# A change to a kernel

A Trainium2 kernel in raw Bass. Each change is traced through the code before it is run; then its result is given, and at the end why.

## The inputs

The reference program's inputs, by name, type and shape:

~~~text
x: float32 [8, 56, 128]
ctx_1024: float32 [8, 1500, 128]
mask_1x1xSxS2_ik1: int32 [1, 1, 56, 1500]
L0_xattn_Wq: float32 [128, 128]
L0_xattn_bq: float32 [128]
L0_xattn_Wk: float32 [128, 128]
L0_xattn_bk: float32 [128]
L0_xattn_Wv: float32 [128, 128]
L0_xattn_bv: float32 [128]
L0_xattn_Wo: float32 [128, 128]
L0_xattn_bo: float32 [128]
L0_ffn_wf: float32 [128, 128]
L0_ffn_uf: float32 [128, 128]
L0_ffn_bf: float32 [128]
L0_ffn_wi: float32 [128, 128]
L0_ffn_ui: float32 [128, 128]
L0_ffn_bi: float32 [128]
L0_ffn_wc: float32 [128, 128]
L0_ffn_uc: float32 [128, 128]
L0_ffn_bc: float32 [128]
L0_ffn_wo: float32 [128, 128]
L0_ffn_uo: float32 [128, 128]
L0_ffn_bo: float32 [128]
L0_ffn_in_c: float32 [128]
L1_xattn_w_q: float32 [128, 128]
L1_xattn_w_k: float32 [128, 128]
L1_xattn_w_v: float32 [128, 128]
L1_xattn_w_o: float32 [128, 128]
L1_xattn_b_o: float32 [128]
L1_ffn_Wg: float32 [128, 8]
L1_ffn_bg: float32 [8]
L1_ffn_W1: float32 [8, 128, 512]
L1_ffn_b1: float32 [8, 512]
L1_ffn_W2: float32 [8, 512, 128]
L1_ffn_b2: float32 [8, 128]
L2_xattn_Wq: float32 [128, 128]
L2_xattn_Wk: float32 [128, 128]
L2_ffn_task_ids: int32 [4]
L2_ffn_gw1: float32 [128, 256]
L2_ffn_gb1: float32 [256]
L2_ffn_gw2: float32 [256, 8]
L2_ffn_gb2: float32 [8]
L2_ffn_We1: float32 [8, 128, 256]
L2_ffn_be1: float32 [8, 256]
L2_ffn_We2: float32 [8, 256, 128]
L2_ffn_be2: float32 [8, 128]
L2_ffn_Ws1: float32 [128, 256]
L2_ffn_bs1: float32 [256]
L2_ffn_Ws2: float32 [256, 128]
L2_ffn_bs2: float32 [128]
L3_xattn_ln1_w: float32 [128]
L3_xattn_ln1_b: float32 [128]
L3_xattn_ln2_w: float32 [128]
L3_xattn_ln2_b: float32 [128]
L3_xattn_Wq: float32 [128, 1024]
L3_xattn_Wkv: float32 [128, 2048]
L3_xattn_Wo: float32 [1024, 128]
L3_ffn_W: float32 [128, 128]
L3_ffn_b: float32 [128]
L3_ffn_lora_down: float32 [4, 100]
L3_ffn_lora_up: float32 [50, 4]
L3_ffn_down_aux: float32 [100, 128]
L3_ffn_up_aux: float32 [128, 50]
~~~

## The kernel

This version passes the check below. Parts that the changes do not touch are left out, as marked.

~~~python
from contextlib import ExitStack
import concourse.bass as bass
from concourse import mybir
F32 = mybir.dt.float32
BF16 = mybir.dt.bfloat16
I32 = mybir.dt.int32
U32 = mybir.dt.uint32
ALU = mybir.AluOpType
ACT = mybir.ActivationFunctionType
X_AX = mybir.AxisListType.X
NB, NQ, D = 8, 56, 128
T = NB * NQ
NK = 1500
CH, CK = 12, 125
NH, DH = 16, 8
# ... lines 16 to 20 left out
NEXP = 8
# ... lines 22 to 24 left out
SCALES = [1.0, 8.0 ** -0.5, 8.0 ** -0.5, 0.125]
PRIME = 1
UNIT = 8 * NQ
PAIR = 2 * NQ
VW = 1 + 2 * DH
BELOW = -3.0e38
WEIGHED = 4
# ... lines 32 to 35 left out
HW = 1 + DH
SPAN = 4
FIRST = [128 * t // NQ for t in range(NT)]
HEADS = [(128 * t + 127) // NQ + 1 - FIRST[t] for t in range(NT)]
GRP = 4
QUAD = 32
RING = 4
TILES_B = PAIRS
# ... lines 44 to 50 left out
class Items:
# ... lines 52 to 69 left out
    def at(self, b, j, half):
# ... lines 71 to 78 left out
            return len(self.prep)
        return self.number(b - 1, ("kt", 2)) + 1
def plan():
    return (("xt", 0), ("xt", 1), ("xt", 2), ("xt", 3)), CH + 1
UNITS = 2 * NB
# ... lines 84 to 90 stand in the diff
    return len(late) + chunks + 2 * chunks + len(late)
class Count:
    def __init__(self, base):
        self.base, self.k = base, 0
    def mark(self, ins):
# ... lines 96 to 108 stand in the diff
    return [(e, k) for e in range(NEXP + which) for k in range(blocks_per(which))]
def blocks_per(which):
    return (FF1, FF2)[which] // 128
def megakernel(nc, A, scratch, out):
    ctx = ExitStack()
    with ctx:
        def sb(name, shape, dt=F32):
            return ctx.enter_context(nc.sbuf_tensor(name, shape, dt))
        sems = {}
        def S(name):
            if name not in sems:
                sems[name] = ctx.enter_context(nc.semaphore(name))
            return sems[name]
# ... lines 122 to 126 left out
        ones = sb("ones", [128, 128])
# ... lines 128 to 138 left out
        COLS = ["bq0", "bq1", "bq2", "bk0", "bk1", "bk2", "bv", "bf", "bi", "bc", "in_c", "w1", "b1", "w2", "b2"]
        col = sb("col", [D, len(COLS)])
        colat = {n: col[:, i:i + 1] for i, n in enumerate(COLS)}
# ... lines 142 to 145 left out
        SUB = sb("SUB", [128, 3, T])
# ... lines 147 to 162 left out
        w1B = sb("w1B", [128, D])
        b1B = sb("b1B", [128, D])
# ... lines 165 to 172 left out
        NAT = sb("NAT", [CK, CH, D])
        CT = sb("CT", [D, NK])
        KTT = sb("KTT", [D, 2, NK3])
        KT = KTT[:, 0, :]
        VV = sb("VV", [128, 2, (CH + 1) * PAIRS * VW])
        VP = VV[:, :, 0:CH * PAIRS * VW].rearrange("p b (c j w) -> p b c j w", c=CH, j=PAIRS)
        V3 = VV[:, :, 0:(CH + 1) * D].rearrange("p b (c d) -> p b c d", d=D)
        ACC = sb("ACC", [128, 2, 2, UNIT])
        QT = ACC[:, :, :, :].rearrange("p a b n -> p (a b n)")[:, 0:ROLLS * T].rearrange("p (n t) -> p n t", n=ROLLS)
        QB = sb("QB", [D, NH, HQ])
        QP = sb("QP", [D, 2, NH * NQ])
        ST = sb("ST", [128, 2, (CH + 1) * UNIT])
        SU = ST[:, :, :].rearrange("p u (c n) -> p u c n", n=UNIT)
# ... lines 186 to 190 left out
        PT = flat[:, 5 * NK:5 * NK + 2 * CH * 128].rearrange("p (r c n) -> p r c n", r=2, c=CH)
        RP = flat[:, 0:RING * NK].rearrange("p (r n) -> p r n", r=RING)
        PR = flat[:, RING * NK:RING * NK + 2 * CH * PAIR].rearrange("p (r c n) -> p r c n", r=2, c=CH)
        SPARE = RING * NK + 2 * CH * PAIR
        NATS = [NAT[:, :, :], flat[0:CK, SPARE:SPARE + CH * D].rearrange("p (c d) -> p c d", c=CH)]
# ... lines 196 to 198 left out
        MM = sb("MM", [PAIR, NK], BF16)
        none = sb("none", [PAIR, 1])
        hm4 = sb("hm4", [D, 4])
        stack = sb("stack", [128, QUAD])
        stack2 = sb("stack2", [128, SPAN * HW])
# ... lines 204 to 212 stand in the diff
        rdp = sb("rdp", [PAIR, PAIRS])
        rdv = sb("rdv", [PAIR, PAIRS, 2])
        ZU = sb("ZU", [PAIR, PAIRS, 2, DH])
        ZS = sb("ZS", [128, 2, 128])
        Z2 = ZS[:, :, :].rearrange("p a n -> p (a n)")[:, 0:NT * SPAN * DH]
        ZT = ZS[:, 1, :]
        cstat = sb("cstat", [CK, CH, 6])
        cmv = sb("cmv", [CK, NB * CH, 2])
        cmvb = sb("cmvb", [CK, CH, 2])
        crs = sb("crs", [CK, NB * CH])
# ... lines 223 to 261 left out
        PS = ctx.enter_context(nc.psum_tensor("PS", [128, 4, 512], F32))
        TR = ctx.enter_context(nc.psum_tensor("TR", [128, 2, 512], F32))
# ... lines 264 to 268 left out
        def rolled(w, n):
            at = (D - QUAD * n) % D
# ... lines 271 to 275 left out
        def stand(eng, sem, value):
            eng.wait_ge(sem, value)
            eng.sem_inc(S("turns"), 1)
        block = ctx.enter_context(nc.Block())
        @block.sync
        def _(sp):
# ... lines 282 to 291 left out
            def context(b, into, signal):
                sp.dma_start(into, A["ctx_1024"][bass.ds(b, 1), :, :].rearrange(
                    "a (p c) d -> p (a c) d", c=CH)).then_inc(S(signal), 16)
# ... lines 295 to 323 left out
            sp.wait_ge(S("nat_used0"), NB + PRIME)
# ... lines 325 to 339 left out
            sp.wait_ge(S("nat_used2"), NB + PRIME)
# ... lines 341 to 349 left out
        def _(pool):
            n = [0]
            def link(ins):
                n[0] += 1
                ins.then_inc(S("pool_step"), 1)
                pool.wait_ge(S("pool_step"), n[0])
            for name in ("nat_used0", "nat_used2", "v3_ready", "xt_made", "k_ps2", "w3_turned", "w3_folded", "scores_out",
                         "tail2", "tr_used2", "p_ready2", "tail0", "tail1", "tail3"):
                pool.sem_inc(S(name), PRIME)
            pool.sem_inc(S("ct_saved"), 16)
# ... lines 360 to 367 stand in the diff
            link(pool.memset(hmask[:, :], 1.0))
            link(pool.affine_select(out=ident[:, :], in_=ident[:, :], compare_op=ALU.not_equal, fill=1.0,
                                    base=0, pattern=[[-1, 128]], channel_multiplier=1))
# ... lines 371 to 376 stand in the diff
                                        base=-QUAD * i, pattern=[[-1, QUAD]], channel_multiplier=1))
            link(pool.memset(stack2[:, :], 0.0))
            for i in range(2):
                link(pool.affine_select(out=stack2[:, :], in_=stack2[:, :], compare_op=ALU.not_equal, fill=1.0,
                                        base=-2 * QUAD * i, pattern=[[-1, SPAN * HW]], channel_multiplier=1))
            for m, w, k in ((hmask, DH, NH), (pm, NQ, 2)):
                link(pool.affine_select(out=m[:, :], in_=m[:, :], compare_op=ALU.is_ge, fill=0.0,
                                        base=0, pattern=[[-w, k]], channel_multiplier=1))
                link(pool.affine_select(out=m[:, :], in_=m[:, :], compare_op=ALU.is_ge, fill=0.0,
                                        base=w - 1, pattern=[[w, k]], channel_multiplier=-1))
# ... lines 387 to 389 left out
            def queries(layer):
                def build(b, par):
                    pool.tensor_tensor(
# ... lines 393 to 396 left out
                        ALU.mult).then_inc(S(f"q_made{layer}"), 1)
# ... lines 398 to 422 left out
            for t in range(NT):
                link(pool.affine_select(out=own[:, t, :], in_=own[:, t, :], compare_op=ALU.is_ge, fill=0.0,
                                        base=128 * t - NQ * FIRST[t], pattern=[[-NQ, SPAN]], channel_multiplier=1))
                link(pool.affine_select(out=own[:, t, :], in_=own[:, t, :], compare_op=ALU.is_ge, fill=0.0,
                                        base=NQ * FIRST[t] - 128 * t + NQ - 1, pattern=[[NQ, SPAN]],
                                        channel_multiplier=-1))
            for k in range(-1, 3):
                link(pool.affine_select(out=same[:, :], in_=same[:, :], compare_op=ALU.not_equal, fill=1.0,
                                        base=-NQ * k, pattern=[[-1, 2 * NQ]], channel_multiplier=1))
            link(pool.memset(m8[:, TOPK:TOPK + 1], -LOWEST))
            link(pool.memset(esel[:, :, :], 0.0))
            link(pool.affine_select(out=esel[:, :, :], in_=esel[:, :, :], compare_op=ALU.not_equal, fill=1.0,
                                    base=0, pattern=[[-1, NEXP], [0, 128]], channel_multiplier=1))
# ... lines 436 to 466 left out
            def top_queries(i, k):
# ... lines 468 to 470 left out
                pool.tensor_tensor(
# ... lines 472 to 474 left out
                    ALU.mult).then_inc(S("qb_ready2"), 1)
            def weights(i, k):
# ... lines 477 to 483 left out
                pool.tensor_tensor(P[:, k % 2, :], P[:, k % 2, :], E[:, :], ALU.mult).then_inc(S("p_ready2"), 1)
# ... lines 485 to 499 left out
            pool.wait_ge(S("moe_done"), 2)
            pool.wait_ge(S("w_l3s"), 16 * 4)
            pool.wait_ge(S("xn_ready"), 8)
            link(pool.tensor_tensor(LN_[:, :, :], XN2[:, :, :],
# ... lines 504 to 510 stand in the diff
                if not isinstance(b, int):
                    stand(pool, S("weighed3"), 2 * b - 3 + WEIGHED)
# ... lines 513 to 563 stand in the diff
                pe.wait_ge(S("xn_ready"), k + 1)
                for b in range(NB):
                    mm = pe.transpose(PM[:, b * NQ:(b + 1) * NQ], src[:, b, :], ident[0:NQ, 0:NQ])
                mm.then_inc(S("xnt_ps"), 1)
                pe.wait_ge(S("xnt_ready"), k + 1)
            def rows_pe(layer):
# ... lines 570 to 572 left out
                def prepare(o, b, par, turn_, what, after):
# ... lines 574 to 592 left out
                    elif kind == "zt":
                        pe.wait_ge(S(f"out_made{layer}"), b)
# ... lines 595 to 608 left out
                def scores(i, k):
# ... lines 610 to 615 left out
                    for n in range(ROLLS):
                        rows_ = slice(QUAD * ((j // 2 + n) % 4), QUAD * ((j // 2 + n) % 4) + QUAD)
                        at = n * 4 * NQ + (j % 2) * PAIR
# ... lines 619 to 659 left out
                def step(i, k):
                    g = 2 * TILES_B * i + k
                    first = isinstance(g, int) and g == 0
# ... lines 663 to 682 left out
                with pe.Fori(0, NB // 2 - 1) as i:
                    for k in range(TILES_B, 3 * TILES_B):
                        step(i, k)
                end = NB // 2 - 1
                for k in range(TILES_B, 2 * TILES_B):
                    step(end, k)
# ... lines 689 to 693 left out
                pe.wait_ge(S(f"tail{layer}"), NB + PRIME)
            def unit_pe():
                late, chunks = plan()
                made, used = S("bank_made3"), S("bank_used3")
                out_made = S("out_made3")
                def size(c):
# ... lines 700 to 713 stand in the diff
                def score(ring, c, par, half):
                    o = bank(ring)[0:size(c), 0:UNIT]
                    pe.matmul(o, KTT[:, par, c * CK:c * CK + size(c)], QP[:, par, half * UNIT:(half + 1) * UNIT],
                              start=True, stop=True).then_inc(made, 1)
                def maxima_turn(u, up):
                    pe.wait_ge(S("chunk_max3"), u + 1)
                    for i in range(4):
                        mm = pe.transpose(TR[0:PAIR, 0, i * CK:(i + 1) * CK],
                                          ACC[0:CK, up, 0, i * PAIR:(i + 1) * PAIR], ident[0:CK, 0:CK])
                    mm.then_inc(S("max_turned3"), 1)
                def maxima_spread(u):
                    pe.wait_ge(S("diag_made3"), u + 1)
                    pe.matmul(TR[0:CK, 1, 0:UNIT], ones[0:PAIR, 0:CK], DG[:, :, :], start=True, stop=True)\
                      .then_inc(S("max_spread3"), 1)
                def weigh(u, b, up, par, p):
# ... lines 729 to 750 stand in the diff
                    for h in range(NH):
                        mm = pe.matmul(y, O3[:, h, :], M3[:, h, :], start=(h == 0), stop=(h == NH - 1))
                    mm.then_inc(S("y_ready3"), 1)
                def first_scores_wait(done, b):
                    pe.wait_ge(used, done)
                    pe.wait_ge(S("v3_ready"), 4 * b + 2 + PRIME)
                def slot(ring, i, s):
                    u, b, bn, bp = 4 * i + s, 2 * i + s // 2, 2 * i + (s + 1) // 2, 2 * i + (s - 1) // 2
                    first, last = isinstance(u, int) and u == 0, isinstance(u, int) and u == UNITS - 1
                    drain = isinstance(u, int) and u == UNITS
                    complete = s % 2 == 1 and not (isinstance(u, int) and u < 3)
                    def part(p):
                        if not first:
                            weigh(u - 1, bp, (s - 1) % 2, ((s - 1) // 2) % 2, p)
# ... lines 765 to 774 stand in the diff
                        scores(0)
                        scores(1)
# ... lines 777 to 798 stand in the diff
                    scores(9)
                    for c in range(10, chunks):
                        scores(c)
# ... lines 802 to 808 stand in the diff
                first_scores_wait(ring.k, 0)
                for c in range(chunks):
                    score(ring, c, 0, 0)
                slot(ring, 0, 0)
                slot(ring, 0, 1)
                n0, turn = ring.k, per_turn()
                assert n0 == ahead()
                with pe.Fori(0, NB // 2 - 1) as i:
# ... lines 817 to 819 left out
                    assert ring.k == turn
# ... lines 821 to 823 left out
                pe.wait_ge(S("tail3"), NB + PRIME)
            def top_pe():
                def turn_weights(b):
                    pe.wait_ge(S("w3_in"), 32 * (b + 1))
                    if not (isinstance(b, int) and b == 0):
                        pe.wait_ge(S("tail2"), b + PRIME)
# ... lines 830 to 843 left out
                def keys(i, kb, n):
# ... lines 845 to 851 left out
                    if n == 0 and not (isinstance(b, int) and b < 3):
                        pe.wait_ge(S("tail2"), b - 2 + PRIME)
# ... lines 854 to 866 left out
                def weigh(i, k):
                    g, b, j = 2 * NT * i + k, 2 * i + k // NT, k % NT
                    def turn(r):
                        n = 3 * g + r
                        if not (isinstance(n, int) and n < 2):
                            pe.wait_ge(S("tr_used2"), n - 1 + PRIME)
# ... lines 873 to 876 left out
                    def gather(r):
# ... lines 878 to 881 left out
                        pe.wait_ge(S("tr_used2"), 3 * g + r + 1 + PRIME)
                        for m, c in enumerate(groups(CH)[r]):
                            at = wide * m % 128
# ... lines 885 to 888 left out
                    if j == 0:
                        pe.wait_ge(S("nat_used2"), b + 1 + PRIME)
                    pe.wait_ge(S("p_ready2"), g + 1 + PRIME)
# ... lines 892 to 899 left out
                def add_groups(i, k):
# ... lines 901 to 904 left out
                    w, at = HEADS[j] * HW, 256 + j * SPAN * HW
                    pe.matmul(PM[:, at:at + w], OU2, (stack2 if HEADS[j] > 3 else stack)[:, 0:w],
                              start=True, stop=True).then_inc(S("added2"), 1)
                def add_heads(b):
                    pe.wait_ge(S("z_ready2"), b + 1)
                    pe.wait_ge(S("k_ready2"), 3 * (b + 3) if not isinstance(b, int) else 3 * min(b + 3, NB))
                    for t in range(NT):
                        at, cols = -128 * t % NQ, DH * FIRST[t]
# ... lines 913 to 1085 left out
        def _(act):
            def std_act(k):
                act.wait_ge(S("var_ready"), k + 1)
                act.activation(std[:, :], mv[:, :, 1], ACT.Sqrt, bias=epst[0:NQ, :]).then_inc(S("std_ready"), 1)
            def ln_act(k, dst=None, w=1.0, bias=0.0):
                std_act(k)
                act.wait_ge(S("xnt_ps"), k + 1)
                act.activation((XNT if dst is None else dst)[:, :], PM[:, 0:T], ACT.Identity,
                               bias=bias, scale=w).then_inc(S("xnt_ready"), 1)
            def q_act(layer):
                act.wait_ge(S("q_ps"), layer + 1)
                for n in range(ROLLS if layer < 2 else 1):
                    ins = act.activation(QT[:, n, :], PS[:, n, 0:T], ACT.Identity,
                                         bias=colat[f"bq{n}"] if layer == 0 else 0.0)
                ins.then_inc(S("q_ready"), 1)
            def rows_act(layer):
                items = Items(layer)
                out_of = S(f"prep_out{layer}")
                def evacuate(o, b, par, what, number):
# ... lines 1105 to 1112 left out
                    if kind == "ct":
                        act.activation(CT[:, n * 500:(n + 1) * 500], o[:, 0:500], ACT.Copy).then_inc(out_of, 1)
# ... lines 1115 to 1117 left out
                    elif kind == "kt":
                        act.activation(KTT[:, par, n * 500:(n + 1) * 500], o[:, 0:500], ACT.Identity,
                                       bias=colat[f"bk{n}"] if layer == 0 else 0.0).then_inc(out_of, 1)
                    elif kind == "v":
                        act.activation(VP[0:CK, par, 3 * n:3 * n + 3, :, 1:VW],
                                       o[0:CK, 0:3 * D].rearrange("p (c j w) -> p c j w", c=3, w=2 * DH),
                                       ACT.Copy).then_inc(out_of, 1)
# ... lines 1125 to 1127 left out
                    else:
                        act.activation(ZT[:, 0:PAIR], o[:, 0:PAIR], ACT.Copy).then_inc(out_of, 1)
# ... lines 1130 to 1134 left out
                def exps(i, k):
                    g = 2 * TILES_B * i + k
                    act.wait_ge(S(f"taken{layer}"), g + 1)
                    act.activation(RP[0:PAIR, k % RING, :], RP[0:PAIR, k % RING, :], ACT.Exp, scale=-1.0,
                                   bias=least_r[:, k % RING:k % RING + 1]).then_inc(S(f"p_made{layer}"), 1)
                def columns(i, k, r):
# ... lines 1141 to 1144 left out
                    act.activation(PR[0:CK, k % 2, 4 * r:4 * r + 4, :], TR[0:CK, (k + r) % 2, 0:4 * PAIR],
                                   ACT.Copy).then_inc(S(f"outer_out{layer}"), 1)
                def raw_out(i, k):
# ... lines 1148 to 1151 left out
                    act.activation(OU[:, :], PO[:, 0:PAIR], ACT.Copy).then_inc(S(f"raw_out{layer}"), 1)
                def step(i, k):
# ... lines 1154 to 1168 left out
                with act.Fori(0, NB // 2 - 1) as i:
                    for k in range(TILES_B, 3 * TILES_B):
                        step(i, k)
                end = NB // 2 - 1
                for k in range(TILES_B, 2 * TILES_B):
                    step(end, k)
                raw_out(end, 2 * TILES_B - 1)
                evacuate(PS[:, 3, :], NB, 0, ("zt", 0), items.before(NB - 1) + len(FINISH))
            def unit_act():
                late, chunks = plan()
                made, used = S("bank_made3"), S("bank_used3")
                def size(c):
                    return CK if c < CH else NQ
                def bank(ring):
                    r, n = ring.next()
                    act.wait_ge(made, n)
                    return PS[:, r, :]
# ... lines 1186 to 1193 stand in the diff
                    o = bank(ring)
                    act.activation(SU[0:size(c), vp, c, :], o[0:size(c), 0:UNIT], ACT.Copy).then_inc(used, 1)
                def exps(u, up, p):
                    act.wait_ge(S("shifted3"), 3 * u + p + 1)
                    w = SU[0:CK, up, 4 * p:4 * p + 4, :]
                    ins = act.activation(w, w, ACT.Exp, scale=SCALES[3])
                    if p == 2:
                        w = SU[0:NQ, up, CH, :]
                        ins = act.activation(w, w, ACT.Exp, scale=SCALES[3])
                    ins.then_inc(S("exp_made3"), 1)
                def slot(ring, i, s):
# ... lines 1205 to 1227 stand in the diff
                prepare(ring, 0, 0)
                for c in range(chunks):
                    copy_out(ring, c, 0)
                slot(ring, 0, 0)
                slot(ring, 0, 1)
                n0, turn = ring.k, per_turn()
                assert n0 == ahead()
# ... lines 1235 to 1241 left out
            def top_act():
                def keys_out(i, kb, n):
                    b = 2 * i + kb
                    act.wait_ge(S("k_ps2"), 3 * b + n + 1 + PRIME)
                    act.activation(KTT[:, kb % 2, n * 500:(n + 1) * 500], PS[:, 3, 0:500], ACT.Copy)\
                       .then_inc(S("k_ready2"), 1)
                def folded_out(b):
                    act.wait_ge(S("w3_folded"), b + 1 + PRIME)
# ... lines 1250 to 1252 left out
                def scores_out(i, k):
# ... lines 1254 to 1258 left out
                    act.activation(SC[:, k % 2, :], PS[:, 0:3, 0:500], ACT.Copy).then_inc(S("scores_out"), 1)
                def values_in(b):
                    act.wait_ge(S("nat_in2"), 16 * (b + 1))
                    act.activation(VN[:, :, :, 1:HW], NAT[:, :, :].rearrange("p c (h w) -> p c h w", h=NH),
                                   ACT.Copy).then_inc(S("nat_used2"), 1)
                def exps(i, k):
                    g = 2 * NT * i + k
                    act.wait_ge(S("max_ready2"), g + 1)
                    act.wait_ge(S("p_ready2"), g + PRIME)
                    act.activation(E[:, :], SC[:, k % 2, :], ACT.Exp, bias=nb[:, k % 2:k % 2 + 1],
                                   scale=SCALES[2]).then_inc(S("e_ready"), 1)
                def tile_out(i, k):
# ... lines 1271 to 1274 left out
                    act.activation(OU2, PO[:, 0:128], ACT.Copy).then_inc(S("tile_out2"), 1)
                def heads_out(b):
                    act.wait_ge(S("added2"), NT * (b + 1))
                    act.activation(OR[:, :], PM[:, 256:256 + NT * SPAN * HW], ACT.Copy).then_inc(S("raw_out2"), 1)
                def step(i, k):
                    g, b, j = 2 * NT * i + k, 2 * i + k // NT, k % NT
                    last = isinstance(b, int) and b == NB - 1
# ... lines 1282 to 1290 left out
                    for r in range(3):
                        act.wait_ge(S("tr_ready2"), 3 * g + r + 1 + TR_PRIME)
                        act.activation(PT[0:CK, k % 2, 4 * r:4 * r + 4, :], TR[0:CK, (k + r) % 2, 0:4 * 128],
                                       ACT.Copy).then_inc(S("tr_used2"), 1)
# ... lines 1295 to 1298 left out
                    if j == NT - 1:
                        act.wait_ge(S("w3_turned"), b + 1 + PRIME)
                        act.activation(W3T[:, :, :], PS[:, 3, 0:3 * D], ACT.Copy).then_inc(S("w3_out"), 1)
# ... lines 1302 to 1399 left out
        def _(dve):
            n = [0]
            chain = Count.sem = S("dve_step")
            def link(ins):
                n[0] += 1
                ins.then_inc(chain, 1)
                dve.wait_ge(chain, n[0])
# ... lines 1407 to 1421 left out
            def rows_dve(layer):
# ... lines 1423 to 1430 left out
                def statistics(cnt, b, last):
                    stand(dve, chain, cnt.mark(last))
                    for c in range(CH):
                        ins = dve.bn_aggr(cmvb[:, c, :], cstat[:, c, :])
# ... lines 1435 to 1455 left out
                def evacuate(b, par, what, number):
                    kind, n = what
                    at = slice(n * 500, (n + 1) * 500)
# ... lines 1459 to 1463 left out
                    if kind == "ct":
                        dve.tensor_copy(CT[:, at], PS[:, 3, 0:500]).then_inc(S(f"prep_out{layer}"), 1)
                        if n == 2:
                            dve.wait_ge(S(f"prep_out{layer}"), number + 1)
                            dve.sem_inc(S("ct_made"), 1)
# ... lines 1469 to 1471 left out
                    else:
                        dve.tensor_copy(KTT[:, par, at], PS[:, 3, 0:500]).then_inc(S(f"prep_out{layer}"), 1)
# ... lines 1474 to 1480 left out
                def output(cnt, b):
                    dve.wait_ge(S(f"added{layer}"), TILES_B * (b + 1))
                    ov = PM[0:PAIR, 0:PAIRS * VW].rearrange("p (j w) -> p j w", w=VW)
                    dve.wait_ge(chain, cnt.mark(dve.reciprocal(
                        rdp[:, :].rearrange("p (j a) -> p j a", a=1), ov[:, :, 0:1])))
                    dve.wait_ge(chain, cnt.mark(dve.tensor_tensor(
                        rdv[:, :, :], rdp[:, :].rearrange("p (j a) -> p j a", a=1).to_broadcast([PAIR, PAIRS, 2]),
                        pm[:, :].rearrange("p (a h) -> p a h", a=1).to_broadcast([PAIR, PAIRS, 2]), ALU.mult)))
                    dve.tensor_tensor(ZU[:, :, :, :],
                                      ov[:, :, 1:VW].rearrange("p j (h d) -> p j h d", d=DH),
                                      rdv[:, :, :].rearrange("p j (h a) -> p j h a", a=1)
                                      .to_broadcast([PAIR, PAIRS, 2, DH]), ALU.mult)\
                       .then_inc(S(f"out_made{layer}"), 1)
                def add(b, number):
                    dve.wait_ge(S(f"prep_made{layer}"), number + 1)
                    xb = X[:, bass.ds(b, 1), :].rearrange("p a d -> p (a d)")
                    dve.tensor_tensor(xb, PS[0:NQ, 3, 0:D], xb, ALU.add).then_inc(S(f"prep_out{layer}"), 1)
                def step(cnt, i, k):
# ... lines 1499 to 1507 left out
                    if layer == 0 and more and 2 <= j < 6:
                        last = gather_in(i + (k // TILES_B + 1) // 2, (k // TILES_B + 1) % 2, range(3 * (j - 2), 3 * (j - 1)))
# ... lines 1510 to 1518 left out
                base = n[0] + cnt.k
                with dve.Fori(0, NB // 2 - 1) as i:
                    cnt = Count(i * marks + base)
                    for k in range(TILES_B, 3 * TILES_B):
                        step(cnt, i, k)
                    assert cnt.k == marks, (layer, cnt.k)
                end = NB // 2 - 1
                cnt = Count(end * marks + base)
                for k in range(TILES_B, 2 * TILES_B):
                    step(cnt, end, k)
                output(cnt, NB - 1)
                add(NB - 1, items.before(NB - 1) + len(FINISH) + 1)
                n[0] = end * marks + base + cnt.k
                dve.wait_ge(S(f"prep_out{layer}"), items.before(NB - 1) + 2 * len(FINISH))
                dve.nop().then_inc(S(f"tail{layer}"), NB)
                dve.wait_ge(S(f"tail{layer}"), NB + PRIME)
                dve.wait_ge(chain, n[0])
            def unit_dve():
# ... lines 1537 to 1570 stand in the diff
                    dve.tensor_tensor(DG[:, :, :],
                                      ident[0:PAIR, 0:PAIR].rearrange("p (a n) -> p a n", a=1)
                                      .to_broadcast([PAIR, 4, PAIR]),
                                      values[:, :].rearrange("p (j a) -> p j a", a=1).to_broadcast([PAIR, 4, PAIR]),
                                      ALU.mult).then_inc(S(name), 1)
                def column_max(cnt, u):
                    dve.wait_ge(S("max_turned3"), u + 1)
                    dve.wait_ge(chain, cnt.mark(dve.tensor_reduce(
                        rmx[:, :], TR[0:PAIR, 0, 0:4 * CK].rearrange("p (j k) -> p j k", j=4), X_AX, ALU.max)))
                    diagonal(rmx, "diag_made3")
                def shift(u, up, p):
                    if p == 0:
                        dve.wait_ge(S("max_spread3"), u + 1)
                    w = SU[0:CK, up, 4 * p:4 * p + 4, :]
                    ins = dve.tensor_tensor(w, w, TR[0:CK, 1, 0:UNIT].rearrange("p (a n) -> p a n", a=1)
                                            .to_broadcast([CK, 4, UNIT]), ALU.subtract)
                    if p == 2:
# ... lines 1588 to 1601 stand in the diff
                    dve.wait_ge(S("y_ready3"), b + 1)
                    xb = X[:, bass.ds(b, 1), :].rearrange("p a d -> p (a d)")
                    dve.tensor_tensor(xb, TR[0:NQ, 0, 128:256], xb, ALU.add).then_inc(S("tail3"), 1)
                def slot(cnt, ring, i, s):
                    u, b = 4 * i + s, 2 * i + s // 2
                    first, last = isinstance(u, int) and u == 0, isinstance(u, int) and u == UNITS - 1
                    drain = isinstance(u, int) and u == UNITS
                    complete = s % 2 == 1 and not (isinstance(u, int) and u < 3)
                    prep = not (isinstance(b, int) and b >= NB - 1)
                    running = {}
# ... lines 1612 to 1647 stand in the diff
                join_max(0, running)
                slot(cnt, ring, 0, 0)
                slot(cnt, ring, 0, 1)
                base, n0, turn = n[0] + cnt.k, ahead(), per_turn()
                assert prep0 + ring.k == n0
                with dve.Fori(0, NB // 2 - 1) as i:
                    cnt, ring = Count(i * MARKS + base), Ring(i * turn + n0, 0)
                    for s in range(2, 6):
                        slot(cnt, ring, i, s)
                    assert cnt.k == MARKS, cnt.k
                last_turn = NB // 2 - 1
                cnt, ring = Count(last_turn * MARKS + base), Ring(last_turn * turn + n0, 0)
# ... lines 1660 to 1662 left out
                dve.wait_ge(S("tail3"), NB + PRIME)
                dve.wait_ge(chain, n[0])
            def top_dve():
                marks = 2 * (13 * NT + 2)
                def tile(i, k, base, tail=False):
                    g, b, j = 2 * NT * i + k, 2 * i + k // NT, k % NT
                    done = [0]
                    at = k % 2
# ... lines 1671 to 1673 left out
                    def mark(ins):
                        done[0] += 1
                        ins.then_inc(chain, 1)
                        return base + done[0]
# ... lines 1678 to 1683 left out
                    def sums():
                        dve.wait_ge(S("raw_out2"), b)
                        mark(recip_sums())
# ... lines 1687 to 1693 left out
                    dve.wait_ge(S("scores_out"), g + 1 + PRIME)
# ... lines 1695 to 1700 left out
                    dve.wait_ge(chain, da)
# ... lines 1702 to 1714 left out
                    dve.wait_ge(chain, da)
                    fewest = mark(dve.tensor_tensor(least[:, :], m8[:, TOPK - 1:TOPK // 2 - 2:-1],
                                                    m8[:, TOPK:TOPK + 1 + TOPK // 2], ALU.min))
                    dve.wait_ge(chain, fewest)
# ... lines 1719 to 1729 left out
                def heads():
                    dve.tensor_tensor(
# ... lines 1732 to 1734 left out
                        ALU.mult).then_inc(S("z_ready2"), 1)
                def add(b):
                    dve.wait_ge(S("y_ready2"), b + 1)
                    xb = X[:, bass.ds(b, 1), :].rearrange("p a d -> p (a d)")
                    dve.tensor_tensor(xb, PS[0:NQ, 3, 0:D], xb, ALU.add).then_inc(S("tail2"), 1)
                for k in range(NT):
                    n[0] += tile(0, k, n[0])
                base = n[0]
# ... lines 1743 to 1863 left out
~~~

## The check

Each version is built for the chip and then run in the instruction-level simulator with its race detector on. The run must end, and the outputs must be finite and agree with the reference within bounds. A version can fail by a data race, a semaphore race, a deadlock, NaN or inf, wrong values, a read of memory that it has not written, or a refusal by the build. The simulator fills memory that was never written with NaN and refuses most reads of bytes that still belong to an earlier tile.

## Change 1, to the kernel above

~~~diff
--- before.py
+++ after.py
@@ -84,7 +84,7 @@
 def per_turn():
     late, chunks = plan()
     n = 4 * chunks + 2 * len(late)
-    assert n % 4 == 0
+    assert n % 3 == 0
     return n
 def ahead():
     late, chunks = plan()
@@ -96,13 +96,13 @@
         self.k += 1
         ins.then_inc(self.sem, 1)
         return self.base + self.k
-MARKS = 52
+MARKS = 36
 class Ring:
     def __init__(self, base, skip):
-        self.base, self.skip, self.k = base, skip % 4, 0
+        self.base, self.skip, self.k = base, skip % 3, 0
     def next(self):
         self.k += 1
-        return (self.skip + self.k - 1) % 4, self.base + self.k
+        return (self.skip + self.k - 1) % 3, self.base + self.k
 def groups(chunks):
     return [list(range(g, min(g + GRP, chunks))) for g in range(0, chunks, GRP)]
 def moe_blocks(which):
@@ -204,9 +204,9 @@
         least_r = sb("least_r", [PAIR, RING])
         rmx = sb("rmx", [PAIR, 4])
         DG = sb("DG", [PAIR, 4, PAIR])
-        PSUMS = SUB[0:CK, 0:2, :]
-        SUMS = SUB[0:CK, 2, :]
+        pick = sb("pick", [128, 128])
         RB = XNT[:, :]
+        SB = SUB[:, 2, :]
         O3 = QB[:, :, 0:NQ]
         pm = sb("pm", [PAIR, 2])
         rdu = sb("rdu", [PAIR, 4])
@@ -360,8 +360,8 @@
             pool.sem_inc(S("pv_ready2"), PV_PRIME)
             pool.sem_inc(S("tr_ready2"), TR_PRIME)
             pool.sem_inc(S("weighed3"), WEIGHED)
-            pool.sem_inc(S("out_made3"), PRIME)
-            pool.sem_inc(S("sums_turned3"), PRIME)
+            pool.sem_inc(S("out_made3"), 2 * PRIME)
+            pool.sem_inc(S("sums_out3"), PRIME)
             link(pool.memset(ident[:, :], 0.0))
             link(pool.memset(ones[:, :], 1.0))
             link(pool.memset(epst[:, :], EPS))
@@ -371,6 +371,10 @@
             link(pool.memset(pm[:, :], 1.0))
             link(pool.memset(VP[:, :, :, :, 0:1], 1.0))
             link(pool.memset(none[:, :], 0.0))
+            link(pool.memset(pick[:, :], 0.0))
+            for i in range(4):
+                link(pool.affine_select(out=pick[:, :], in_=pick[:, :], compare_op=ALU.not_equal, fill=1.0,
+                                        base=-QUAD * i, pattern=[[0, 128]], channel_multiplier=1))
             link(pool.memset(stack[:, :], 0.0))
             for i in range(4):
                 link(pool.affine_select(out=stack[:, :], in_=stack[:, :], compare_op=ALU.not_equal, fill=1.0,
@@ -504,7 +508,6 @@
                                     w2B[:, :].rearrange("p (a d) -> p a d", a=1).to_broadcast([NQ, NB, D]), ALU.mult))
             link(pool.tensor_tensor(LN_[:, :, :], LN_[:, :, :],
                                     b2B[:, :].rearrange("p (a d) -> p a d", a=1).to_broadcast([NQ, NB, D]), ALU.add))
-            base = n[0]
             pool.wait_ge(S("lat_t"), 1)
             pool.wait_ge(S("q3_ready"), NH)
             def keys_queries(b, par):
@@ -513,51 +516,17 @@
                 pool.tensor_copy(KTT[:, par, NK:NK3], LT[:, bass.ds(b * NQ, NQ)]).then_inc(S("v3_ready"), 1)
                 pool.tensor_copy(QP[:, par, :].rearrange("p (h q) -> p h q", q=NQ),
                                  Q3[:, :, bass.ds(b * NQ, NQ)]).then_inc(S("v3_ready"), 1)
-            def values3(b, par, step):
                 if not isinstance(b, int):
                     stand(pool, S("weighed3"), 2 * b - 2 + WEIGHED)
                 pool.tensor_copy(V3[0:NQ, par, CH, :], LN_[:, bass.ds(b, 1), :].rearrange("p a d -> p (a d)"))\
                     .then_inc(S("v3_ready"), 1)
-                pool.wait_ge(S("cn_ready"), b + 1)
-                pool.tensor_tensor(V3[0:CK, par, 0:CH, :], NAT[:, :, :],
-                                   w1B[0:CK, :].rearrange("p (a d) -> p a d", a=1).to_broadcast([CK, CH, D]),
-                                   ALU.mult).then_inc(S("pool_step"), 1)
-                pool.wait_ge(S("pool_step"), step + 1)
-                pool.tensor_tensor(V3[0:CK, par, 0:CH, :], V3[0:CK, par, 0:CH, :],
-                                   b1B[0:CK, :].rearrange("p (a d) -> p a d", a=1).to_broadcast([CK, CH, D]),
-                                   ALU.add).then_inc(S("v3_ready"), 1)
-                return step + 1
-            def sums3(u, up, step):
-                pool.wait_ge(S("exp_made3"), 3 * u + 1)
-                pool.tensor_tensor(PSUMS[:, :, :], SU[0:CK, up, 0:2, :], SU[0:CK, up, 2:4, :], ALU.add)\
-                    .then_inc(S("pool_step"), 1)
-                for k, c in enumerate((4, 6, 8, 10)):
-                    if c in (4, 8):
-                        pool.wait_ge(S("exp_made3"), 3 * u + c // 4 + 1)
-                    pool.wait_ge(S("pool_step"), step + k + 1)
-                    pool.tensor_tensor(PSUMS[:, :, :], PSUMS[:, :, :], SU[0:CK, up, c:c + 2, :], ALU.add)\
-                        .then_inc(S("pool_step"), 1)
-                pool.wait_ge(S("pool_step"), step + 5)
-                pool.wait_ge(S("sums_turned3"), u + PRIME)
-                pool.tensor_tensor(SUMS[:, :], PSUMS[:, 0, :], PSUMS[:, 1, :], ALU.add).then_inc(S("pool_step"), 1)
-                pool.wait_ge(S("pool_step"), step + 6)
-                pool.tensor_tensor(SUMS[0:NQ, :], SUMS[0:NQ, :], SU[0:NQ, up, CH, :], ALU.add)\
-                    .then_inc(S("sums_made3"), 1)
-                return step + 6
-            def batch3(b, par, step):
-                keys_queries(b, par)
-                step = sums3(2 * b - 2, 0, step)
-                step = values3(b, par, step)
-                return sums3(2 * b - 1, 1, step)
+                stand(pool, S("values_made3"), b + 1)
+                pool.tensor_copy(V3[0:CK, par, 0:CH, :], NAT[:, :, :]).then_inc(S("v3_ready"), 1)
             keys_queries(0, 0)
-            base = batch3(1, 1, values3(0, 0, base))
-            per = 2 * (6 + 1 + 6)
+            keys_queries(1, 1)
             with pool.Fori(1, NB // 2) as i:
-                step = i * per + (base - per)
                 for par in range(2):
-                    step = batch3(2 * i + par, par, step)
-            base += (NB // 2 - 1) * per
-            sums3(UNITS - 1, 1, sums3(UNITS - 2, 0, base))
+                    keys_queries(2 * i + par, par)
         @block.tensor
         def _(pe):
             def ln_pe(k, src):
@@ -700,14 +669,14 @@
                     return CK if c < CH else NQ
                 def bank(ring):
                     r, n = ring.next()
-                    if not (isinstance(n, int) and n <= 4):
-                        pe.wait_ge(used, n - 4)
+                    if not (isinstance(n, int) and n <= 3):
+                        pe.wait_ge(used, n - 3)
                     return PS[:, r, :]
                 def prepare(ring, b):
                     for kind, g in late:
                         o = bank(ring)
                         if g == 0:
-                            pe.wait_ge(S("cn_ready"), b + 1)
+                            pe.wait_ge(S("values_made3"), b + 1)
                         for i in range(3):
                             mm = pe.transpose(o[:, i * CK:(i + 1) * CK], NAT[:, 3 * g + i, :], ident[0:CK, 0:CK])
                         mm.then_inc(made, 1)
@@ -729,22 +698,22 @@
                     o = (PO, PM)[up]
                     if p == 0:
                         pe.wait_ge(S("v3_ready"), 4 * b + 4 + PRIME)
+                        stand(pe, S("sums_out3"), u + PRIME)
+                        stand(pe, out_made, u - 1 + 2 * PRIME)
                     pe.wait_ge(S("exp_made3"), 3 * u + p + 1)
                     cs = [4 * p, 4 * p + 1, 4 * p + 2, 4 * p + 3] + ([CH] if p == 2 else [])
                     for c in cs:
-                        mm = pe.matmul(o[:, 0:UNIT], V3[0:size(c), par, c, :], SU[0:size(c), up, c, :],
-                                       start=(c == 0), stop=(c == chunks - 1))
+                        pe.matmul(o[:, 0:UNIT], V3[0:size(c), par, c, :], SU[0:size(c), up, c, :],
+                                  start=(c == 0), stop=(c == chunks - 1))
+                    for c in cs:
+                        at = QUAD * (c % 4)
+                        mm = pe.matmul(PS[at:at + 1, 3, 0:UNIT], ones[0:size(c), 0:1], SU[0:size(c), up, c, :],
+                                       start=(c < 4), stop=(c == CH or 9 <= c < CH))
                     if p == 2:
                         mm.then_inc(S("weighed3"), 1)
-                def sums_turn(u):
-                    pe.wait_ge(S("sums_made3"), u + 1)
-                    for i in range(4):
-                        mm = pe.matmul(TR[0:PAIR, 0, i:i + 1], SUMS[:, i * PAIR:(i + 1) * PAIR], ones[0:CK, 0:1],
-                                       start=True, stop=True)
-                    mm.then_inc(S("sums_turned3"), 1)
                 def sums_spread(u):
-                    pe.wait_ge(S("sums_diag"), u + 1)
-                    pe.matmul(TR[:, 0, 0:UNIT], ones[0:PAIR, :], DG[:, :, :], start=True, stop=True)\
+                    pe.wait_ge(S("sums_out3"), u + 1 + PRIME)
+                    pe.matmul(TR[:, 0, 0:UNIT], pick[:, :], SB, start=True, stop=True)\
                       .then_inc(S("sums_spread3"), 1)
                 def project(b):
                     y = TR[0:NQ, 0, 128:256]
@@ -765,10 +734,9 @@
                     def scores(c):
                         if not (last or drain):
                             score(ring, c, ((s + 1) // 2) % 2, (s + 1) % 2)
+                    second = first or isinstance(u, int) and u == 1
                     part(0)
                     if not drain:
-                        if not first:
-                            pe.wait_ge(out_made, u - 1 + PRIME)
                         maxima_turn(u, s % 2)
                         if s % 2 and not last:
                             first_scores_wait(ring.base + ring.k, bn)
@@ -777,22 +745,18 @@
                         maxima_spread(u)
                         scores(2)
                         scores(3)
-                        if complete:
-                            pe.wait_ge(out_made, 2 * (b - 1) + 2 + PRIME)
-                    if not first:
-                        if drain:
-                            pe.wait_ge(out_made, u - 1 + PRIME)
-                        sums_turn(u - 1)
+                    if drain:
+                        pe.wait_ge(S("tail3"), NB - 1 + PRIME)
+                    if not second:
+                        sums_spread(u - 2)
                     part(1)
-                    if not first:
-                        sums_spread(u - 1)
                     scores(4)
                     scores(5)
-                    if not drain and complete:
-                        pe.wait_ge(S("rb_out"), u)
-                        project(b - 1)
                     scores(6)
                     scores(7)
+                    if not drain and complete:
+                        pe.wait_ge(out_made, u - 1 + 2 * PRIME)
+                        project(b - 1)
                     prep = not (last or drain) and not (isinstance(b, int) and b == NB - 1)
                     part(2)
                     scores(8)
@@ -802,7 +766,9 @@
                     if prep and s % 2 == 0:
                         prepare(ring, b + 1)
                     if drain:
-                        pe.wait_ge(out_made, 2 * (NB - 1) + 2 + PRIME)
+                        pe.wait_ge(out_made, u - 1 + 2 * PRIME)
+                        sums_spread(u - 1)
+                        pe.wait_ge(out_made, u + 2 * PRIME)
                         project(NB - 1)
                 ring = Ring(0, 0)
                 prepare(ring, 0)
@@ -1186,8 +1152,7 @@
                 def prepare(ring, b, par):
                     for kind, g in late:
                         o = bank(ring)
-                        act.activation(KTT[:, par, g * 375:(g + 1) * 375], o[:, 0:375], ACT.Identity,
-                                       scale=colat["w1"], bias=colat["b1"]).then_inc(used, 1)
+                        act.activation(KTT[:, par, g * 375:(g + 1) * 375], o[:, 0:375], ACT.Copy).then_inc(used, 1)
                     act.wait_ge(used, ring.base + ring.k)
                     act.nop().then_inc(S("xt_made"), 1)
                 def copy_out(ring, c, vp):
@@ -1205,23 +1170,24 @@
                     u, b, par = 4 * i + s, 2 * i + s // 2, (s // 2 + 1) % 2
                     last = isinstance(u, int) and u == UNITS - 1
                     prep = not (isinstance(b, int) and b == NB - 1)
-                    def spread_out():
-                        act.wait_ge(S("sums_spread3"), u)
-                        act.activation(RB, TR[:, 0, 0:UNIT], ACT.Copy).then_inc(S("rb_out"), 1)
+                    first = isinstance(u, int) and u == 0
+                    def sums_out():
+                        act.wait_ge(S("weighed3"), u + WEIGHED)
+                        if not (isinstance(u, int) and u == 1):
+                            act.wait_ge(S("sums_spread3"), u - 1)
+                        act.activation(SB, PS[:, 3, 0:UNIT], ACT.Copy).then_inc(S("sums_out3"), 1)
                     if isinstance(u, int) and u == UNITS:
-                        spread_out()
+                        sums_out()
                         return
                     exps(u, s % 2, 0)
-                    if not last and not (isinstance(u, int) and u == 0):
-                        act.wait_ge(S("sums_made3"), u)
                     for p in range(3):
                         for c in range(4 * p, 4 * p + 4 if p < 2 else chunks):
-                            if c == 4 and not (isinstance(u, int) and u == 0):
-                                spread_out()
                             if not last:
                                 copy_out(ring, c, (s + 1) % 2)
                         if p < 2:
                             exps(u, s % 2, p + 1)
+                    if not first:
+                        sums_out()
                     if prep and s % 2 == 0:
                         prepare(ring, b + 1, par)
                 ring = Ring(0, 0)
@@ -1537,34 +1503,41 @@
                 late, chunks = plan()
                 used = S("bank_used3")
                 out_made = S("out_made3")
-                def batch_in(b):
+                def batch_in(cnt, b):
                     dve.wait_ge(S("nat_in3"), 16 * (b + 1))
                     for c in range(CH):
                         ins = dve.tensor_scalar(
                             NAT[:, c, :], NAT[:, c, :],
                             cmv[:, bass.ds(b * CH + c, 1), 0:1].rearrange("p a s -> p (a s)"),
                             crs[:, bass.ds(b * CH + c, 1)], ALU.subtract, ALU.mult)
-                    ins.then_inc(S("cn_ready"), 1)
+                    stand(dve, chain, cnt.mark(ins))
+                    stand(dve, chain, cnt.mark(dve.tensor_tensor(
+                        NAT[:, :, :], NAT[:, :, :],
+                        w1B[0:CK, :].rearrange("p (a d) -> p a d", a=1).to_broadcast([CK, CH, D]), ALU.mult)))
+                    dve.tensor_tensor(NAT[:, :, :], NAT[:, :, :],
+                                      b1B[0:CK, :].rearrange("p (a d) -> p a d", a=1).to_broadcast([CK, CH, D]),
+                                      ALU.add)\
+                       .then_inc(S("values_made3"), 1)
                 def size(c):
                     return CK if c < CH else NQ
                 def chunk_max(cnt, ring, c, vp, last):
                     _, n = ring.next()
-                    if c in (0, 2):
+                    if c % 2 == 0 and c < CH or c == 1:
                         return
                     dve.wait_ge(used, n)
-                    k = size(c)
-                    if c in (1, 3):
-                        a = c // 2
-                        last[a] = cnt.mark(dve.tensor_tensor(ACC[0:CK, vp, a, :], SU[0:CK, vp, c - 1, :],
-                                                             SU[0:CK, vp, c, :], ALU.max))
+                    if c == 3:
+                        last[0] = cnt.mark(dve.tensor_tensor(ACC[0:CK, vp, :, :], SU[0:CK, vp, 0:2, :],
+                                                             SU[0:CK, vp, 2:4, :], ALU.max))
                         return
-                    a = c % 2
-                    dve.wait_ge(chain, last[a])
-                    last[a] = cnt.mark(dve.tensor_tensor(ACC[0:k, vp, a, :], ACC[0:k, vp, a, :],
-                                                         SU[0:k, vp, c, :], ALU.max))
+                    dve.wait_ge(chain, last[0])
+                    if c == CH:
+                        last[0] = cnt.mark(dve.tensor_tensor(ACC[0:NQ, vp, 0, :], ACC[0:NQ, vp, 0, :],
+                                                             SU[0:NQ, vp, CH, :], ALU.max))
+                        return
+                    last[0] = cnt.mark(dve.tensor_tensor(ACC[0:CK, vp, :, :], ACC[0:CK, vp, :, :],
+                                                         SU[0:CK, vp, c - 1:c + 1, :], ALU.max))
                 def join_max(vp, last):
                     dve.wait_ge(chain, last[0])
-                    dve.wait_ge(chain, last[1])
                     dve.tensor_tensor(ACC[0:CK, vp, 0, :], ACC[0:CK, vp, 0, :], ACC[0:CK, vp, 1, :], ALU.max)\
                        .then_inc(S("chunk_max3"), 1)
                 def diagonal(values, name):
@@ -1588,14 +1561,12 @@
                         w = SU[0:NQ, up, CH, :]
                         ins = dve.tensor_tensor(w, w, TR[0:NQ, 1, 0:UNIT], ALU.subtract)
                     ins.then_inc(S("shifted3"), 1)
-                def sums(cnt, u):
-                    dve.wait_ge(S("sums_turned3"), u + 1 + PRIME)
-                    dve.wait_ge(chain, cnt.mark(dve.reciprocal(rdu[:, :], TR[0:PAIR, 0, 0:4])))
-                    diagonal(rdu, "sums_diag")
-                def output(u, up):
+                def output(cnt, u, b, up):
                     o = (PO, PM)[up][:, 0:UNIT]
-                    dve.wait_ge(S("rb_out"), u + 1)
-                    dve.wait_ge(S("weighed3"), u + 1 + WEIGHED)
+                    dve.wait_ge(S("sums_spread3"), u + 1)
+                    if not (isinstance(u, int) and u < 2):
+                        stand(dve, S("y_ready3"), b)
+                    dve.wait_ge(chain, cnt.mark(dve.reciprocal(RB, TR[:, 0, 0:UNIT])))
                     dve.tensor_tensor(O3[:, 8 * up:8 * up + 8, :], o.rearrange("p (h q) -> p h q", q=NQ),
                                       RB.rearrange("p (h q) -> p h q", q=NQ), ALU.mult).then_inc(out_made, 1)
                 def add(b):
@@ -1612,36 +1583,35 @@
                     def maxima(c):
                         if not last:
                             chunk_max(cnt, ring, c, (s + 1) % 2, running)
+                    second = first or isinstance(u, int) and u == 1
                     if drain:
-                        sums(cnt, u - 1)
-                        output(u - 1, (s - 1) % 2)
+                        output(cnt, u - 2, b - 1, s % 2)
+                        output(cnt, u - 1, b - 1, (s - 1) % 2)
                         add(NB - 1)
                         return
                     column_max(cnt, u)
                     shift(u, s % 2, 0)
                     shift(u, s % 2, 1)
-                    if not first:
-                        sums(cnt, u - 1)
+                    if not second:
+                        output(cnt, u - 2, b - 1, s % 2)
                     for c in range(4):
                         maxima(c)
                     shift(u, s % 2, 2)
                     if prep and s % 2 == 0:
-                        batch_in(b + 1)
-                    maxima(4)
-                    maxima(5)
+                        batch_in(cnt, b + 1)
+                    for c in range(4, 10):
+                        maxima(c)
                     if complete:
                         add(b - 1)
-                    for c in range(6, chunks):
+                    for c in range(10, chunks):
                         maxima(c)
                     if not last:
                         join_max((s + 1) % 2, running)
-                    if not first:
-                        output(u - 1, (s - 1) % 2)
                     if prep and s % 2 == 0:
                         ring.k += len(late)
                 prep0 = len(late)
                 cnt, ring = Count(n[0]), Ring(prep0, 0)
-                batch_in(0)
+                batch_in(cnt, 0)
                 running = {}
                 for c in range(chunks):
                     chunk_max(cnt, ring, c, 0, running)
~~~

### Trace

1. The diff in order.
   - `per_turn` asserts divisibility by 3, `MARKS` becomes 36, and `Ring` cycles over PS banks 0 to 2.
   - `PSUMS`/`SUMS` go; `pick` [128,128] arrives and `SB = SUB[:, 2, :]`.
   - The prime of `out_made3` becomes 2, and `sums_out3` gets 1.
   - Pool builds `pick`, drops its sums and its affine, and only copies into V3.
   - PE sums exponentials into PS bank 3, spreads unit u-2 through `pick` into TR bank 0, and moves `project`.
   - ACT copies bank 3 to SB; its key evacuation becomes a plain copy.
   - DVE applies w1B and b1B in NAT, takes maxima in pairs, and takes the reciprocal into RB.

2. Constants. `late` has 4 groups and `chunks` is 13, so a turn is 52 + 8 = 60, which divides by 3. `ahead()` is 4 + 13 + 26 + 4 = 47. DVE marks per slot: one in `column_max`, one in `output`, and in `chunk_max` c = 3, 5, 7, 9, 11, 12 give six. Four slots give 32, and two `batch_in` calls add two each: 36. The assertion holds.

3. Does a three-bank ring stall? In slot 0, scores 0, 1, 2 are n = 18, 19, 20 and need `used` 15, 16, 17, all supplied by the prologue. Score 3 needs 18, which is ACT's copy after `exps(u, 0)`. That needs `shifted3`, whose `max_spread3` PE issued before score 2. Score 7 needs the copy of chunk 4, after `exps` p = 1. Score 8 needs the copy of chunk 5. No cycle. The loop's PE and ACT Ring constructions are left out; only the modulus changes in what is printed.

4. `pick`: the affine value is p - 32i, so rows 0, 32, 64 and 96 become 1 over all columns and the rest stay 0. In `weigh`, chunk c writes row 32*(c % 4). Starts occur at c = 0..3, one per quadrant; stops at 9, 10, 11 and 12. Chunks 0, 4, 8, 12 share quadrant 0. The Trainium skill's PSUM page states that first_mm clears a bank by the quadrants written, so the four groups do not erase one another. Each output starts at an allowed column-tile partition.

5. ACT reads all 128 rows of `PS[:, 3, 0:UNIT]` although only four are fresh. Are the others NaN? Earlier layers fill bank 3 over 128 partitions: `dve.tensor_copy(CT[:, at], PS[:, 3, 0:500])` reads it in full. Those rows are written and finite, and `pick` multiplies them by zero.

6. Reuse of bank 3 and SB. `weigh(u)` waits for `sums_out3` at u + 1. With prime 1, that is u ACT copies, through unit u-1. At u = 0 only the prime is needed. ACT in slot u waits for `weighed3` at u + 4, hence units through u-1, and `sums_spread3` at u-1, hence spread u-2 has read SB. PE makes that spread earlier in slot u. Slot 1 skips it because nothing was spread. SB has all 128 partitions written before `pick` multiplies it.

7. PO/PM reuse. `weigh(u)` waits for `out_made` at u + 1; minus the prime 2, that is u - 1 outputs, through unit u-2, the last reader of that parity. `output(u)` dropped its `weighed3` wait, but `sums_spread3` at u + 1 follows `sums_out3`, which follows `weighed3` for u. The order remains.

8. TR bank 0 in slot u. The maxima transposes land, then `column_max` reads and makes `diag_made3`; PE waits for that before `maxima_spread` and then `sums_spread(u - 2)`. The reciprocal reads it, `out_made` reaches u + 1, and PE waits exactly there before `project`. `add` reads y before `join_max`, whose `chunk_max3` gates the next `maxima_turn`. ACT no longer reads this bank. The last slot has no `join_max`; drain waits for `tail3` at 8, seven adds plus prime, which closes it.

9. O3 and RB. `output(u-2)` waits for `y_ready3` at b-1. At u = 4, b = 2 it needs one project, made in slot 3. At loop slots 2 and 3 the value is 0. RB is written by the reciprocal and read by the following multiply under a chain wait.

10. Drain, u = 16. PE weighs unit 15 and spreads 14. DVE outputs 14, making `out_made` 17; ACT's `sums_out` has `weighed3` 20 and `sums_spread3` 15. PE spreads 15, making 16. DVE outputs 15, making 18, and PE projects batch 7. No wait points forward.

11. SU overwrite. ACT's copies for unit u+1 hit the parity that `weigh(u-1)` reads. Scores 0, 4 and 8 follow parts 0, 1 and 2, including the new sum matmuls, and ACT waits for `bank_made3`. The removed `sums_made3` wait guarded only Pool, which no longer reads SU.

12. Pool and NAT. `keys_queries` makes four `v3_ready` increments per batch, as PE's 4b+4 expects. For batch 2 it waits for `weighed3` at 1 and then 2 above prime, reached in slots 1 and 2; scores of batch 2 start in slot 3. `values_made3` for batch b+1 comes in slot 2b, before PE's `prepare` at that slot's end. Affine in NAT once feeds both keys and values, and ACT drops its own, so it is not applied twice. The NAT reload waits are left out.

13. Who orders DVE's read of w1B and b1B after their load? Pool had `w_l3s` 64 before its former read. Apart from DVE's own `chain`, the printed `batch_in` waits only for `nat_in3`. DVE's wait, if any, lies in left-out lines before `unit_dve`, as do the loads; the printed lines neither show a fault nor close this. It stays the main risk.

14. Maxima: c = 3 joins chunks 0,1 with 2,3; c = 5 to 11 take pairs, each waiting for `used` of the later chunk; c = 12 touches NQ rows. ACC is [128, 2, 2, UNIT], so shapes match. `pick` adds 512 bytes per partition; the total cannot be formed.

15. The traced handshakes, counts and arithmetic agree. The riskiest printed new access is the whole read of bank 3, closed by `weighed3` before it and `sums_out3` after it. The unresolved DVE read of w1B could be a race, but nothing printed proves it. The forecast is a pass.

Verdict before the run: it passes the check (chance of passing: 73 in 100).

### Result

The version passed the check. It also gave the right result on a Trainium2 chip.

## Why change 1 passed

A near version failed with a data race:

~~~text
PsumBankConflict: PSUM bank conflict (core 0): PE WRITE(TR) and the earlier DVE READ(TR) both use PSUM bank 4, partitions 0-31, and nothing orders them: the earlier instruction is DVE instruction #2275 and engine PE is only synchronized with DVE instructions through #2274.
Prior Instruction I-14082 : DVE TensorTensor wait:S[y_ready3]>=7 out=[dt.float32@X_set+768:[[1024, 56], [1, 128]]] in=[dt.float32@TR_set+128:[[1024, 56], [1, 128]], dt.float32@X_set+768:[[1024, 56], [1, 128]]] op=AluOpType.add  update:S[tail3]++1
[cut]
~~~

From that version to this one:

~~~diff
--- before.py
+++ after.py
@@ -521,5 +521,5 @@
                 pool.tensor_copy(V3[0:NQ, par, CH, :], LN_[:, bass.ds(b, 1), :].rearrange("p a d -> p (a d)"))\
                     .then_inc(S("v3_ready"), 1)
-                pool.wait_ge(S("values_made3"), b + 1)
+                stand(pool, S("values_made3"), b + 1)
                 pool.tensor_copy(V3[0:CK, par, 0:CH, :], NAT[:, :, :]).then_inc(S("v3_ready"), 1)
             keys_queries(0, 0)
@@ -746,4 +746,6 @@
                         scores(2)
                         scores(3)
+                    if drain:
+                        pe.wait_ge(S("tail3"), NB - 1 + PRIME)
                     if not second:
                         sums_spread(u - 2)
~~~

The weakest point is TR bank 0 in the drain slot, `u = 16`. In earlier slots DVE runs `add` before `join_max`. The `chunk_max3` increment then gates PE's next `maxima_turn`, so PE's later writes to the bank follow the read of y. The slot of unit 15 is `last` and runs no `join_max`, and the drain runs no `maxima_turn`. PE therefore goes from `part(0)` to `sums_spread(u - 2)`, which writes `TR[:, 0, 0:UNIT]`.

The line that orders this is `pe.wait_ge(S("tail3"), NB - 1 + PRIME)`. Its value is 8: the prime of 1 plus the seven adds for batches 0 to 6.

The near version lacks it. Its message names a DVE add with `wait:S[y_ready3]>=7`, which is `add(6)`, and an unordered PE write to bank 4. PS fills banks 0 to 3, so bank 4 is TR bank 0. The message does not print the PE instruction; `sums_spread(14)` is likely. The other difference, `stand` on `values_made3`, concerns Pool and not this pair.

The deciding rule comes from the message and from the Trainium skill's PSUM page: two engines on one bank and quadrant must be ordered.

The trace in hindsight. The forecast was right. Step 8 decided it: it names the missing `join_max`, the drain's `tail3` wait and the count of 8, and the near version's message confirms that place. Step 15 ranked the read of PS bank 3 as the riskiest access, while the near run broke at the TR bank of step 8. Step 13 left DVE's read of w1B and b1B open because the lines before `unit_dve` are left out; the pass settles it for the simulator, and the correct chip result agrees. Steps 3 and 12 also touched left-out lines, the loop's Ring constructions and the NAT reload waits, and the pass settles both for the simulator.

To carry over. When a change moves a PSUM write in a software-pipelined loop, recheck the drain slot: list which handshakes the last slots skip, and find the wait that orders the write after the other engine's last read of that bank.
